# A change to a kernel

A Trainium2 kernel in Tile for eight cores. Each change is traced through the code before it is run; then its result is given, and at the end why.

## The inputs

From the reference program:

~~~python
kernel_name = 'mk_decoder_postln_d1_seqx_r8_faa8b7'
~~~

The reference program's inputs, by name, type and shape, before any split over the cores:

~~~text
x: bfloat16 [8, 256, 128]
ctx_1024: bfloat16 [8, 256, 128]
L0_attn_ln_w: bfloat16 [128]
L0_attn_ln_b: bfloat16 [128]
L0_attn_W_in: bfloat16 [128, 580]
L0_attn_dt_bias: bfloat16 [4]
L0_attn_A_log: bfloat16 [4]
L0_attn_D: bfloat16 [4]
L0_attn_rms_w: bfloat16 [256]
L0_attn_W_out: bfloat16 [256, 128]
L0_xattn_Wq: bfloat16 [128, 128]
L0_xattn_bq: bfloat16 [128]
L0_xattn_Wk: bfloat16 [128, 128]
L0_xattn_bk: bfloat16 [128]
L0_xattn_Wv: bfloat16 [128, 128]
L0_xattn_bv: bfloat16 [128]
L0_xattn_Wo: bfloat16 [128, 128]
L0_xattn_bo: bfloat16 [128]
L0_ffn_gate_kernel: bfloat16 [128, 8]
L0_ffn_w0: bfloat16 [8, 128, 512]
L0_ffn_w1: bfloat16 [8, 128, 512]
L0_ffn_wo: bfloat16 [8, 512, 128]
~~~

## The kernel

This version passes the check below.

~~~python
import numpy as np
import ml_dtypes
from concourse import bass, mybir
F32 = mybir.dt.float32
BF16 = mybir.dt.bfloat16
AF = mybir.ActivationFunctionType
ALU = mybir.AluOpType
PSUM = bass.MemoryType.PSUM
def input_shard_spec():
    return {
        "x": (("core_a", "core_b", "hbm"), None, None),
        "ctx_1024": (("core_a", "core_b", "hbm"), None, None),
    }
C_ID, C_SL, C_U, C_NG, C_HM, C_HB, C_TB, C_TC, C_END = 0, 128, 256, 384, 512, 516, 532, 788, 1044
def _consts():
    c = np.zeros((128, C_END), np.float32)
    i = np.arange(128)
    c[:, C_ID:C_ID + 128] = np.eye(128)
    c[:, C_SL:C_SL + 128] = i[:, None] > i[None, :]
    c[:, C_U:C_U + 128] = i[:, None] <= i[None, :]
    c[:, C_NG:C_NG + 128] = -30000.0 * (i[:, None] > i[None, :])
    t = np.arange(256, dtype=np.float32)
    inv = (1.0 / 10000.0 ** (np.arange(0, 16, 2, dtype=np.float32) / 16.0)).astype(np.float32)
    ang = t[None, :] * inv[:, None]
    cos = np.ones((32, 256), np.float32)
    sin = np.zeros((32, 256), np.float32)
    cos[0:16:2] = np.cos(ang)
    cos[1:16:2] = np.cos(ang)
    sin[0:16:2] = -np.sin(ang)
    sin[1:16:2] = np.sin(ang)
    c[:, C_TB:C_TB + 256] = 0.5 * np.concatenate([cos, sin, cos, sin], 0)
    c[:, C_TC:C_TC + 256] = 0.5 * np.concatenate([cos, cos, sin, sin], 0)
    for j in range(4):
        c[:, C_HM + j] = ((i // 8) % 4) == j
    c[:, C_HB:C_HB + 16] = (i[:, None] // 8) == np.arange(16)[None, :]
    return c.astype(ml_dtypes.bfloat16)
def kernel(tc, ins, outs):
    nc = tc.nc
    V, S, G, T, SP = nc.vector, nc.scalar, nc.gpsimd, nc.tensor, nc.sync
    out = outs[0]
    ctab = nc.inline_tensor(_consts(), name="ktab")
    with tc.sbuf_pool(name="sb", bufs=1) as sb:
        def st(shape, dt, name):
            return sb.tile(shape, dt, name=name)
        _ms = tc.manual_schedule()
        _ms.__enter__()
        x_sb = st([128, 2, 128], BF16, "x_sb")
        cst = st([128, C_END], BF16, "cst")
        WX = st([128, 580], BF16, "WX")
        lnw = st([128, 1], BF16, "lnw")
        lnb = st([128, 1], BF16, "lnb")
        brow = st([128, 260], BF16, "brow")
        e0 = st([128, 128], BF16, "e0")
        alog = st([128, 4], BF16, "alog")
        dsk = st([128, 4], BF16, "dsk")
        ctx = st([128, 2, 128], BF16, "ctx")
        wr = st([128, 4, 128], BF16, "wr")
        bq = st([128, 1], BF16, "bq")
        bk = st([128, 1], BF16, "bk")
        boc = st([128, 1], BF16, "boc")
        rmsw = st([128, 2], BF16, "rmsw")
        wout = st([128, 2, 128], BF16, "wout")
        gate = st([128, 8], BF16, "gate")
        w0 = st([128, 8, 512], BF16, "w0")
        w1 = st([128, 8, 512], BF16, "w1")
        wo = st([128, 8, 4, 128], BF16, "wo")
        def col(v):
            return v[:].rearrange("(p a) -> p a", a=1)
        def row(v):
            return v[:].rearrange("(a p) -> a p", a=1)
        V.memset(brow[:], 0.0)
        SP.dma_start(out=x_sb[:], in_=ins["x"][0].rearrange("(t p) d -> p t d", p=128))
        S.dma_start(out=WX[:], in_=ins["L0_attn_W_in"][:, :])
        SP.dma_start(out=cst[:, 0:C_TB], in_=ctab[:, 0:C_TB])
        S.dma_start(out=alog[:], in_=ins["L0_attn_A_log"][:].partition_broadcast(128))
        SP.dma_start(out=lnw[:], in_=col(ins["L0_attn_ln_w"]))
        S.dma_start(out=lnb[:], in_=col(ins["L0_attn_ln_b"]))
        SP.dma_start(out=brow[0:1, 0:4], in_=row(ins["L0_attn_dt_bias"]))
        SP.dma_start(out=cst[:, C_TB:], in_=ctab[:, C_TB:])
        SP.dma_start(out=dsk[:], in_=ins["L0_attn_D"][:].partition_broadcast(128))
        SP.dma_start(out=ctx[:], in_=ins["ctx_1024"][0].rearrange("(t p) d -> p t d", p=128))
        for i, nm in enumerate(("Wk", "Wv", "Wq", "Wo")):
            SP.dma_start(out=wr[:, i, :], in_=ins["L0_xattn_" + nm][:, :])
        SP.dma_start(out=wout[:], in_=ins["L0_attn_W_out"][:, :].rearrange("(c p) d -> p c d", p=128))
        SP.dma_start(out=rmsw[:], in_=ins["L0_attn_rms_w"][:].rearrange("(c p) -> p c", p=128))
        SP.dma_start(out=bk[:], in_=col(ins["L0_xattn_bk"]))
        SP.dma_start(out=brow[0:1, 4:132], in_=row(ins["L0_xattn_bv"]))
        SP.dma_start(out=bq[:], in_=col(ins["L0_xattn_bq"]))
        SP.dma_start(out=gate[:], in_=ins["L0_ffn_gate_kernel"][:, :])
        SP.dma_start(out=brow[0:1, 132:260], in_=row(ins["L0_xattn_bo"]))
        SP.dma_start(out=boc[:], in_=col(ins["L0_xattn_bo"]))
        for q in range(4):
            e2 = slice(2 * q, 2 * q + 2)
            SP.dma_start(out=w0[:, e2, :], in_=ins["L0_ffn_w0"][e2].rearrange("e d f -> d e f"))
            SP.dma_start(out=w1[:, e2, :], in_=ins["L0_ffn_w1"][e2].rearrange("e d f -> d e f"))
            SP.dma_start(out=wo[:, e2], in_=ins["L0_ffn_wo"][e2].rearrange("e (p c) d -> p e c d", p=128))
        ident = cst[:, C_ID:C_ID + 128]
        SLm = cst[:, C_SL:C_SL + 128]
        Um = cst[:, C_U:C_U + 128]
        NGm = cst[:, C_NG:C_NG + 128]
        ones = st([128, 128], BF16, "ones")
        V.memset(ones[:], 1.0)
        wz = st([128, 512], BF16, "wz")
        V.memset(wz[:], 0.0)
        nhalf = st([128, 2], F32, "nhalf")
        V.memset(nhalf[:], -0.5)
        ebase = st([128, 4], F32, "ebase")
        V.memset(ebase[:], float(np.float32(np.e)))
        V.memset(e0[:], 0.0)
        V.memset(e0[0:1, :], 1.0)
        mean1 = st([128, 128], BF16, "mean1")
        V.memset(mean1[:], 1.0 / 128)
        Vx = st([128, 2, 16, 9], BF16, "Vx")
        G.memset(Vx[:], 1.0)
        warm = st([128, 4], F32, "warm")
        S.activation(out=warm[:, 0:1], in_=nhalf[:, 0:1], func=AF.Softplus)
        def powh(dst, src):
            G.tensor_tensor(out=dst, in0=src, in1=nhalf[:, 0:dst.shape[1]], op=ALU.pow)
        bsts = {}
        def ln_a(src, eps, nm):
            bst = st([128, 6], F32, nm + "_st")
            mv = st([128, 2], F32, nm + "_mv")
            rs = st([128, 1], F32, nm + "_rs")
            V.bn_stats(out=bst[:], in_=src)
            V.bn_aggr(out=mv[:], in_=bst[:])
            V.tensor_scalar(out=rs[:], in0=mv[:, 1:2], scalar1=eps, scalar2=None, op0=ALU.add)
            powh(rs[:], rs[:])
            return mv, rs
        def norm(dst, src, mv, rs):
            V.tensor_scalar(out=dst, in0=src, scalar1=mv[:, 0:1], scalar2=rs[:], op0=ALU.subtract, op1=ALU.mult)
        OT = st([128, 2, 128], BF16, "OT")
        QT = st([128, 2, 128], BF16, "QT")
        Kx = st([128, 4, 256], BF16, "Kx")
        x1b = st([128, 2, 128], BF16, "x1b")
        y1 = st([128, 2, 128], F32, "y1")
        wT = st([128, 4, 128], BF16, "wT")
        Gc = st([128, 8], F32, "Gc")
        Gcb = st([128, 8], BF16, "Gcb")
        WG = st([128, 8], BF16, "WG")
        lgx = st([128, 2, 8], F32, "lgx")
        y1T = st([128, 2, 128], F32, "y1T")
        mv2, rs2 = [None, None], [None, None]
        isq8 = float(1.0 / np.sqrt(np.float32(8.0)))
        with tc.psum_pool(name="pP", bufs=1) as pP, tc.sbuf_pool(name="mw", bufs=4) as mw:
            pools = {}
            pAm = tc.psum_pool(name="pA", bufs=1)
            pools["a"] = pAm.__enter__()
            def ps(bank, shape, dt=F32, name="p"):
                return (pools["a"] if bank in "ABCD" else pP).tile(shape, dt, tag="bank" + bank, name=name)
            hTp = ps("A", [128, 256], BF16, "hTp")
            dtp = ps("B", [128, 2, 4], F32, "dtp")
            bcp = ps("C", [128, 2, 256], F32, "bcp")
            xp = ps("D", [128, 2, 256], F32, "xp")
            zp = ps("E", [128, 2, 256], F32, "zp")
            sg = [None, None, ps("F", [128, 4, 128], F32, "sg2")]
            def pe_warm(bank, n):
                w_ = ps(bank, [128, 512], F32, "wup")
                for _ in range(n):
                    T.matmul(w_[:], lhsT=ones[:], rhs=wz[:], start=True, stop=True)
            pe_warm("H", 8)
            bst = st([128, 2, 6], F32, "l1_st")
            mv1 = st([128, 2, 2], F32, "l1_mv")
            rs1 = st([128, 2], F32, "l1_rs")
            for t in range(2):
                V.bn_stats(out=bst[:, t, :], in_=x_sb[:, t, :])
            for t in range(2):
                V.bn_aggr(out=mv1[:, t, :], in_=bst[:, t, :])
            V.tensor_scalar(out=rs1[:], in0=mv1[:, :, 1], scalar1=1e-6, scalar2=None, op0=ALU.add)
            powh(rs1[:], rs1[:])
            aneg = st([128, 4], F32, "aneg")
            G.tensor_tensor(out=aneg[:], in0=ebase[:], in1=alog[:], op=ALU.pow)
            b_lhs = st([128, 2, 128], BF16, "b_lhs")
            for i in range(2):
                wsl = WX[:, 512 + 32 * i:544 + 32 * i]
                pr = wsl.rearrange("p (a b) -> p a b", b=2)
                if i == 0:
                    dst = b_lhs[:, 0, :].rearrange("p (r s k) -> p s r k", r=2, s=2)
                else:
                    dst = b_lhs[:, 1, :].rearrange("p (s r k) -> p s r k", r=2, s=2)
                V.tensor_copy(out=dst[:, 0], in_=wsl.unsqueeze(1).to_broadcast([128, 2, 32]))
                dsw = dst[:, 1].rearrange("p r (a b) -> p r a b", b=2)
                for b in range(2):
                    V.tensor_copy(out=dsw[:, :, :, b], in_=pr[:, :, 1 - b].unsqueeze(1).to_broadcast([128, 2, 16]))
            x2x = st([128, 2, 128], F32, "x2x")
            S.activation(out=x2x[:], in_=x_sb[:], func=AF.Copy, scale=2.0)
            xn = st([128, 2, 128], BF16, "xn")
            hT = st([128, 256], BF16, "hT")
            for t in range(2):
                V.tensor_scalar(out=xn[:, t, :], in0=x_sb[:, t, :], scalar1=mv1[:, t, 0:1], scalar2=rs1[:, t:t + 1],
                                op0=ALU.subtract, op1=ALU.mult)
                T.transpose(hTp[:, t * 128:(t + 1) * 128], xn[:, t, :], ident)
            V.tensor_scalar(out=hT[:], in0=hTp[:], scalar1=lnw[:], scalar2=lnb[:], op0=ALU.mult, op1=ALU.add)
            sg[0] = ps("A", [128, 4, 128], F32, "sg0")
            for t in range(2):
                T.matmul(dtp[:, t, :], lhsT=hT[:, t * 128:(t + 1) * 128], rhs=WX[:, 576:580], start=True, stop=False)
                T.matmul(dtp[:, t, :], lhsT=e0[:], rhs=brow[:, 0:4], start=False, stop=True)
            for i in range(2):
                T.matmul(bcp[:, i, :], lhsT=b_lhs[:, i, :], rhs=hT[:], start=True, stop=True)
            for t in range(2):
                T.matmul(xp[:, t, :], lhsT=hT[:, t * 128:(t + 1) * 128], rhs=WX[:, 256:512], start=True, stop=True)
            for c in range(2):
                T.matmul(zp[:, c, :], lhsT=WX[:, c * 128:(c + 1) * 128], rhs=hT[:], start=True, stop=True)
            dt = st([128, 2, 4], F32, "dt")
            S.activation(out=dt[:], in_=dtp[:], func=AF.Softplus)
            S.activation(out=warm[:, 1:2], in_=nhalf[:, 0:1], func=AF.Exp)
            sg[1] = ps("B", [128, 4, 128], F32, "sg1")
            ab = st([128, 2, 4], BF16, "ab")
            V.scalar_tensor_tensor(out=ab[:], in0=dt[:], scalar=-1.0, in1=aneg[:].unsqueeze(1).to_broadcast([128, 2, 4]),
                                   op0=ALU.mult, op1=ALU.mult)
            AU = st([128, 2, 4, 128], BF16, "AU")
            for t in range(2):
                V.tensor_tensor(out=AU[:, t], in0=Um.unsqueeze(1).to_broadcast([128, 4, 128]),
                                in1=ab[:, t, :].unsqueeze(2).to_broadcast([128, 4, 128]), op=ALU.mult)
            dth = st([128, 2, 4], F32, "dth")
            V.tensor_scalar(out=dth[:], in0=dt[:], scalar1=0.5, scalar2=None, op0=ALU.mult)
            idD = st([128, 4, 128], BF16, "idD")
            dskf = st([128, 4], F32, "dskf")
            G.tensor_scalar(out=dskf[:], in0=dsk[:], scalar1=0.5, scalar2=None, op0=ALU.mult)
            for h in range(4):
                G.tensor_scalar(out=idD[:, h, :], in0=ident, scalar1=dskf[:, h:h + 1], scalar2=None, op0=ALU.mult)
            woutw = st([128, 2, 128], BF16, "woutw")
            for c in range(2):
                G.tensor_scalar(out=woutw[:, c, :], in0=wout[:, c, :], scalar1=rmsw[:, c:c + 1], scalar2=16.0,
                                op0=ALU.mult, op1=ALU.mult)
            hmf = st([128, 4], F32, "hmf")
            bkm = st([128, 4], F32, "bkm")
            G.tensor_copy(out=hmf[:], in_=cst[:, C_HM:C_HM + 4])
            G.tensor_scalar(out=bkm[:], in0=hmf[:], scalar1=bk[:], scalar2=None, op0=ALU.mult)
            identf = st([128, 128], F32, "identf")
            G.tensor_copy(out=identf[:], in_=ident)
            for i in range(2):
                T.matmul(sg[i][:], lhsT=ident, rhs=NGm.unsqueeze(1).to_broadcast([128, 4, 128]), start=True, stop=False)
                T.matmul(sg[i][:], lhsT=SLm, rhs=AU[:, i], start=False, stop=True)
            tb = st([128, 2, 256], BF16, "tb")
            S.activation(out=tb[:], in_=bcp[:], func=AF.Tanh, scale=0.5)
            PBC = st([128, 2, 256], BF16, "PBC")
            V.scalar_tensor_tensor(out=PBC[:], in0=tb[:], scalar=1.0, in1=bcp[:], op0=ALU.add, op1=ALU.mult)
            V.tensor_tensor(out=PBC[:], in0=PBC[:], in1=cst[:, C_TB:C_TB + 512].rearrange("p (a b) -> p a b", a=2), op=ALU.mult)
            gp = ps("C", [128, 3, 128], F32, "gp")
            T.matmul(gp[:, 0, :], lhsT=PBC[:, 0, 0:128], rhs=PBC[:, 1, 0:128], start=True, stop=True)
            T.matmul(gp[:, 1, :], lhsT=PBC[:, 0, 128:256], rhs=PBC[:, 1, 128:256], start=True, stop=True)
            T.matmul(gp[:, 2, :], lhsT=PBC[:, 0, 0:128], rhs=PBC[:, 1, 128:256], start=True, stop=True)
            T.matmul(sg[2][:], lhsT=SLm, rhs=ab[:, 0, :].unsqueeze(2).to_broadcast([128, 4, 128]), start=True, stop=False)
            T.matmul(sg[2][:], lhsT=ones[:], rhs=AU[:, 1], start=False, stop=True)
            pe_warm("A", 2)
            tx = st([128, 2, 256], BF16, "tx")
            tz = st([128, 2, 256], BF16, "tz")
            sz = st([128, 2, 256], BF16, "sz")
            Px = st([128, 2, 256], BF16, "Px")
            Xc = st([128, 2, 256], BF16, "Xc")
            L = st([128, 3, 4, 128], BF16, "L")
            M = st([128, 3, 4, 128], BF16, "M")
            gs = st([128, 2, 128], BF16, "gs")
            S.activation(out=L[:, 0], in_=sg[0][:], func=AF.Exp)
            S.activation(out=tx[:], in_=xp[:], func=AF.Tanh, scale=0.5)
            S.activation(out=tz[:], in_=zp[:], func=AF.Tanh, scale=0.5)
            S.activation(out=L[:, 1], in_=sg[1][:], func=AF.Exp)
            def mkP(t):
                V.scalar_tensor_tensor(out=Px[:, t], in0=tx[:, t], scalar=1.0, in1=xp[:, t], op0=ALU.add, op1=ALU.mult)
                G.tensor_tensor(out=Xc[:, t].rearrange("p (h d) -> p h d", h=4), in0=Px[:, t].rearrange("p (h d) -> p h d", h=4),
                                in1=dth[:, t, :].unsqueeze(2).to_broadcast([128, 4, 64]), op=ALU.mult)
            def mkM(i):
                g_ = gp[:, 0, :] if i == 0 else gs[:, i - 1, :]
                V.tensor_tensor(out=M[:, i], in0=L[:, i], in1=g_.unsqueeze(1).to_broadcast([128, 4, 128]), op=ALU.mult)
            def mkz(t):
                s_ = slice(t * 128, t * 128 + 128)
                V.scalar_tensor_tensor(out=sz[:, :, s_], in0=tz[:, :, s_], scalar=1.0, in1=zp[:, :, s_], op0=ALU.add, op1=ALU.mult)
            mkP(0)
            mkM(0)
            S.copy(out=gs[:], in_=gp[:, 1:3, :])
            S.activation(out=L[:, 2], in_=sg[2][:], func=AF.Exp)
            mkz(0)
            mkP(1)
            wTp = ps("G", [128, 4, 128], BF16, "wTp")
            for i in range(4):
                T.transpose(wTp[:, i, :], wr[:, i, :], ident)
            S.copy(out=wT[:], in_=wTp[:])
            yz = st([128, 2, 2, 128], BF16, "yz")
            sq = st([128, 2, 2, 128], BF16, "sq")
            x1T = st([128, 2, 128], BF16, "x1T")
            yp, op_, ss_, rr = [None] * 2, [None] * 2, [None] * 2, [None] * 2
            def ystage(lt):
                yp[lt] = ps("AF"[lt], [128, 2, 128], F32, f"yp{lt}")
                for h in range(4):
                    dst = yp[lt][64 * (h % 2):64 * (h % 2) + 64, h // 2, :]
                    hs = slice(h * 64, h * 64 + 64)
                    T.matmul(dst, lhsT=Px[:, lt, hs], rhs=idD[:, h, :], start=True, stop=False)
                    if lt == 0:
                        T.matmul(dst, lhsT=Xc[:, 0, hs], rhs=M[:, 0, h, :], start=False, stop=True)
                    else:
                        T.matmul(dst, lhsT=Xc[:, 1, hs], rhs=M[:, 1, h, :], start=False, stop=False)
                        T.matmul(dst, lhsT=Xc[:, 0, hs], rhs=M[:, 2, h, :], start=False, stop=True)
            def yzstage(lt):
                V.tensor_tensor(out=yz[:, lt], in0=sz[:, :, lt * 128:(lt + 1) * 128], in1=yp[lt][:], op=ALU.mult)
                V.tensor_tensor(out=sq[:, lt], in0=yz[:, lt], in1=yz[:, lt], op=ALU.mult)
                ss_[lt] = ps("CA"[lt], [128, 1], F32, f"ss{lt}")
                op_[lt] = ps("BG"[lt], [128, 128], F32, f"op{lt}")
                for c in range(2):
                    T.matmul(ss_[lt][:], lhsT=sq[:, lt, c, :], rhs=ones[:, 0:1], start=(c == 0), stop=(c == 1))
                for c in range(2):
                    T.matmul(op_[lt][:, 0:128], lhsT=yz[:, lt, c, :], rhs=woutw[:, c, :], start=(c == 0), stop=(c == 1))
            def rms(lt):
                rr[lt] = st([128, 1], F32, f"rr{lt}")
                V.tensor_scalar(out=rr[lt][:], in0=ss_[lt][:], scalar1=4e-6 * 256, scalar2=None, op0=ALU.add)
                powh(rr[lt][:], rr[lt][:])
            def y1stage(lt):
                V.scalar_tensor_tensor(out=y1[:, lt, :], in0=op_[lt][:, 0:128], scalar=rr[lt][:], in1=x2x[:, lt, :],
                                       op0=ALU.mult, op1=ALU.add)
            def ln2(lt):
                mv2[lt], rs2[lt] = ln_a(y1[:, lt, :], 1e-5, f"l2{lt}")
            def x1norm(lt):
                norm(x1b[:, lt, :], y1[:, lt, :], mv2[lt], rs2[lt])
            def x1stage(lt):
                x1Tp = ps("AG"[lt], [128, 128], BF16, f"x1Tp{lt}")
                T.transpose(x1Tp[:], x1b[:, lt, :], ident)
                V.tensor_copy(out=x1T[:, lt], in_=x1Tp[:])
            def qstage(lt):
                qp = ps("BG"[lt], [128, 128], F32, f"qp{lt}")
                T.matmul(qp[:], lhsT=wT[:, 2, :], rhs=x1T[:, lt], start=True, stop=True)
                V.tensor_scalar(out=QT[:, lt], in0=qp[:], scalar1=bq[:], scalar2=None, op0=ALU.add)
            ystage(0)
            cTp = ps("H", [128, 256], BF16, "cTp")
            cT = st([128, 256], BF16, "cT")
            for t in range(2):
                T.transpose(cTp[:, t * 128:(t + 1) * 128], ctx[:, t, :], ident)
            S.copy(out=cT[:], in_=cTp[:])
            yzstage(0)
            mkM(1)
            rms(0)
            mkM(2)
            ystage(1)
            mkz(1)
            kp = ps("C", [128, 256], F32, "kp")
            T.matmul(kp[:], lhsT=wT[:, 0, :], rhs=cT[:], start=True, stop=True)
            vp = ps("D", [128, 2, 128], F32, "vp")
            for t in range(2):
                T.matmul(vp[:, t, :], lhsT=cT[:, t * 128:(t + 1) * 128], rhs=wT[:, 1, :], start=True, stop=False)
                T.matmul(vp[:, t, :], lhsT=e0[:], rhs=brow[:, 4:132], start=False, stop=True)
            for j in range(4):
                S.activation(out=Kx[:, j, :], in_=kp[:], func=AF.Identity, scale=hmf[:, j:j + 1], bias=bkm[:, j:j + 1])
            S.copy(out=Vx[:, :, :, 0:8], in_=vp[:].rearrange("p t (h d) -> p t h d", h=16))
            def router_xa(t):
                y1Tp = ps("H", [128, 128], F32, f"y1Tp{t}")
                T.transpose(y1Tp[:], y1[:, t, :], identf[:])
                V.tensor_copy(out=y1T[:, t, :], in_=y1Tp[:])
            def router_xb(t):
                lgp = ps("H", [128, 8], F32, f"lgp{t}")
                T.matmul(lgp[:], lhsT=y1T[:, t, :], rhs=Gc[:], start=True, stop=True)
                V.tensor_scalar(out=lgx[:, t, :], in0=lgp[:], scalar1=rs2[t][:], scalar2=None, op0=ALU.mult)
            y1stage(0)
            ln2(0)
            gm = ps("H", [128, 32], F32, "gm")
            T.matmul(gm[:, 0:8], lhsT=mean1[:], rhs=gate[:], start=True, stop=True)
            pe_warm("E", 2)
            yzstage(1)
            pe_warm("E", 3)
            x1norm(0)
            rms(1)
            x1stage(0)
            pe_warm("E", 1)
            y1stage(1)
            qstage(0)
            pe_warm("E", 1)
            ln2(1)
            V.tensor_tensor(out=Gc[:], in0=gate[:], in1=gm[:, 0:8], op=ALU.subtract)
            V.tensor_copy(out=Gcb[:], in_=Gc[:])
            pAm.__exit__(None, None, None)
            res = st([128, 2, 128], BF16, "res")
            gcount = [0]
            def pg(shape, dt=F32, name="g"):
                gcount[0] += 1
                return ps("GH"[gcount[0] % 2], shape, dt, name)
            xT = st([128, 2, 128], BF16, "xT")
            xe = st([128, 2, 8, 128], BF16, "xe")
            sps, pts, os_ = {}, {}, {}
            def s_unit(u):
                t, jj, gg = u // 4, (u // 2) % 2, u % 2
                sps[u] = pools["s"].tile([128, 2, 2, 2, 128], F32, tag="s", bufs=2, name="sp")
                for ji in range(2):
                    for kt in range(2):
                        for gi in range(2):
                            g, j = 2 * gg + gi, 2 * jj + ji
                            T.matmul(sps[u][:, gi, ji, kt, :], lhsT=Kx[32 * g:32 * g + 32, j, kt * 128:(kt + 1) * 128],
                                     rhs=QT[32 * g:32 * g + 32, t, :], start=True, stop=True)
            def e_unit(u):
                pts[u] = mw.tile([128, 2, 2, 2, 128], BF16, tag="pt", name="pt")
                S.activation(out=pts[u][:], in_=sps[u][:], func=AF.Exp, scale=isq8)
            on = {}
            def o_unit(u):
                t, jj, gg = u // 4, (u // 2) % 2, u % 2
                if u % 4 == 0:
                    on[t] = ps("EF"[t], [128, 16, 9], F32, f"on{t}")
                for gi in range(2):
                    for ji in range(2):
                        h = 4 * (2 * gg + gi) + 2 * jj + ji
                        for kt in range(2):
                            T.matmul(on[t][:, h, :], lhsT=pts[u][:, gi, ji, kt, :], rhs=Vx[:, kt, h, :],
                                     start=(kt == 0), stop=(kt == 1))
            R = {}
            def r0(t):
                rec = st([128, 16], F32, f"rec{t}")
                V.reciprocal(out=rec[:], in_=on[t][:, :, 8])
                at = R[t, "at"] = st([128, 16, 8], BF16, f"at{t}")
                V.tensor_tensor(out=at[:], in0=on[t][:, :, 0:8], in1=rec[:].unsqueeze(2).to_broadcast([128, 16, 8]), op=ALU.mult)
                R[t, "oTp"] = pg([128, 128], BF16, "oTp")
            def r0t(t):
                oTp, at = R[t, "oTp"], R[t, "at"]
                T.transpose(oTp[:], at[:].rearrange("p h d -> p (h d)"), ident)
            def r0c(t):
                V.tensor_copy(out=OT[:, t, :], in_=R[t, "oTp"][:])
            def r1(t):
                ap_ = R[t, "ap"] = pg([128, 136], F32, "ap")
                T.matmul(ap_[:, 0:128], lhsT=ident, rhs=x1b[:, t, :], start=True, stop=False)
                T.matmul(ap_[:, 0:128], lhsT=e0[:], rhs=brow[:, 132:260], start=False, stop=False)
                T.matmul(ap_[:, 0:128], lhsT=OT[:, t, :], rhs=wT[:, 3, :], start=False, stop=True)
                T.matmul(ap_[:, 128:136], lhsT=boc[:].to_broadcast([128, 128]), rhs=Gcb[:], start=True, stop=False)
                T.matmul(ap_[:, 128:136], lhsT=OT[:, t, :], rhs=WG[:], start=False, stop=True)
            def r2(t):
                ap_ = R[t, "ap"]
                R[t, "ln"] = ln_a(ap_[:, 0:128], 1e-5, f"l3{t}")
                lgs = R[t, "lgs"] = st([128, 8], F32, f"lgs{t}")
                V.tensor_tensor(out=lgs[:], in0=lgx[:, t, :], in1=ap_[:, 128:136], op=ALU.add)
                m8 = st([128, 8], F32, f"m8{t}")
                V.max(out=m8[:], in_=lgs[:])
                nb = R[t, "nb"] = st([128, 1], F32, f"nb{t}")
                V.tensor_scalar(out=nb[:], in0=m8[:, 0:1], scalar1=m8[:, 1:2], scalar2=0.5, op0=ALU.add, op1=ALU.mult)
                mk = R[t, "mk"] = st([128, 8], F32, f"mk{t}")
                V.tensor_scalar(out=mk[:], in0=lgs[:], scalar1=m8[:, 1:2], scalar2=0.5, op0=ALU.is_ge, op1=ALU.mult)
            def r3(t):
                mv3, rs3 = R[t, "ln"]
                d8 = R[t, "d8"] = st([128, 8], F32, f"d8{t}")
                V.tensor_scalar(out=d8[:], in0=R[t, "lgs"][:], scalar1=R[t, "nb"][:], scalar2=rs3[:], op0=ALU.subtract, op1=ALU.mult)
                x2b = R[t, "x2b"] = st([128, 128], BF16, f"x2b{t}")
                norm(x2b[:], R[t, "ap"][:, 0:128], mv3, rs3)
            def r3b(t):
                xTp = R[t, "xTp"] = pg([128, 128], BF16, "xTp")
                T.transpose(xTp[:], R[t, "x2b"][:], ident)
            def r3c(t):
                V.tensor_copy(out=xT[:, t, :], in_=R[t, "xTp"][:])
            def r3t(t):
                tg = R[t, "tg"] = st([128, 8], F32, f"tg{t}")
                S.activation(out=tg[:], in_=R[t, "d8"][:], func=AF.Tanh)
            def r4(t):
                cb = R[t, "cb"] = st([128, 8], BF16, f"cb{t}")
                V.scalar_tensor_tensor(out=cb[:], in0=R[t, "tg"][:], scalar=1.0, in1=R[t, "mk"][:], op0=ALU.add, op1=ALU.mult)
            def r5(t, hf):
                cbp = pg([128, 4, 128], F32, "cbp")
                for e in range(4):
                    T.matmul(cbp[:, e, :], lhsT=R[t, "cb"][:, 4 * hf + e:4 * hf + e + 1].to_broadcast([128, 128]), rhs=ident,
                             start=True, stop=True)
                R[t, "cbp", hf] = cbp
            def r6(t, hf):
                V.tensor_tensor(out=xe[:, t, 4 * hf:4 * hf + 4, :], in0=xT[:, t, :].unsqueeze(1).to_broadcast([128, 4, 128]),
                                in1=R[t, "cbp", hf][:], op=ALU.mult)
            def acc_start(t):
                R[t, "acc"] = ps("EF"[t], [128, 128], F32, f"moe{t}")
                T.matmul(R[t, "acc"][:], lhsT=ident, rhs=R[t, "x2b"][:], start=True, stop=False)
            H = {}
            done = [0, 0]
            OFF = (1, 4, 6, 9, 12)
            def h_warm(n):
                for _ in range(n):
                    hw = pools["h"].tile([128, 512], F32, tag="h", bufs=4, name="hw")
                    T.matmul(hw[:], lhsT=ones[:], rhs=wz[:], start=True, stop=True)
            def m_h1(u):
                t, e = u // 8, u % 8
                H[u, 1] = pools["h"].tile([128, 512], F32, tag="h", bufs=4, name="h1")
                for c in range(4):
                    T.matmul(H[u, 1][:, c * 128:(c + 1) * 128], lhsT=w0[:, e, c::4], rhs=xT[:, t, :], start=True, stop=True)
            def m_h2(u):
                t, e = u // 8, u % 8
                H[u, 2] = pools["h"].tile([128, 512], F32, tag="h", bufs=4, name="h2")
                for c in range(4):
                    T.matmul(H[u, 2][:, c * 128:(c + 1) * 128], lhsT=w1[:, e, c::4], rhs=xe[:, t, e, :], start=True, stop=True)
            def m_silu(u):
                sl = H[u, "sl"] = mw.tile([128, 512], BF16, tag="sl", name="sl")
                S.activation(out=sl[:], in_=H[u, 1][:], func=AF.Silu)
            def m_mul(u):
                it = H[u, "it"] = mw.tile([128, 512], BF16, tag="it", name="it")
                if u in OFF:
                    h2s = mw.tile([128, 512], BF16, tag="h2s", bufs=2, name="h2s")
                    S.copy(out=h2s[:], in_=H[u, 2][:])
                    G.tensor_tensor(out=it[:], in0=H[u, "sl"][:], in1=h2s[:], op=ALU.mult)
                else:
                    V.tensor_tensor(out=it[:], in0=H[u, "sl"][:], in1=H[u, 2][:], op=ALU.mult)
            def m_wo(u):
                t, e = u // 8, u % 8
                for c in range(4):
                    T.matmul(R[t, "acc"][:], lhsT=H[u, "it"][:, c * 128:(c + 1) * 128], rhs=wo[:, e, c, :],
                             start=False, stop=(done[t] == 7 and c == 3))
                done[t] += 1
            def fin_a(t):
                R[t, "ln4"] = ln_a(R[t, "acc"][:], 1e-5, f"l4{t}")
            def fin_b(t):
                norm(res[:, t, :], R[t, "acc"][:], *R[t, "ln4"])
            pSm = tc.psum_pool(name="pS", bufs=1, reuse_waits="tile")
            pools["s"] = pSm.__enter__()
            s_unit(0)
            s_unit(1)
            T.matmul(gm[:, 8:16], lhsT=wr[:, 3, :], rhs=Gcb[:], start=True, stop=True)
            V.tensor_copy(out=WG[:], in_=gm[:, 8:16])
            router_xa(0)
            pe_warm("F", 1)
            x1norm(1)
            e_unit(0)
            s_unit(2)
            x1stage(1)
            o_unit(0)
            e_unit(1)
            qstage(1)
            pe_warm("F", 1)
            s_unit(3)
            o_unit(1)
            pe_warm("F", 1)
            e_unit(2)
            s_unit(4)
            o_unit(2)
            router_xb(0)
            pe_warm("F", 1)
            e_unit(3)
            s_unit(5)
            o_unit(3)
            r0(0)
            router_xa(1)
            pe_warm("F", 1)
            e_unit(4)
            s_unit(6)
            r0t(0)
            r0c(0)
            pe_warm("F", 1)
            o_unit(4)
            r1(0)
            r2(0)
            e_unit(5)
            s_unit(7)
            o_unit(5)
            router_xb(1)
            pe_warm("E", 2)
            r3(0)
            e_unit(6)
            o_unit(6)
            pe_warm("E", 1)
            r3b(0)
            r3c(0)
            e_unit(7)
            pe_warm("E", 1)
            S.activation(out=warm[:, 2:3], in_=nhalf[:, 0:1], func=AF.Silu)
            o_unit(7)
            r0(1)
            pe_warm("E", 1)
            r0t(1)
            r0c(1)
            pSm.__exit__(None, None, None)
            pHm = tc.psum_pool(name="pH", bufs=1, reuse_waits="tile")
            pools["h"] = pHm.__enter__()
            r3t(0)
            m_h1(0)
            r1(1)
            m_h1(1)
            r2(1)
            r4(0)
            r5(0, 0)
            r6(0, 0)
            r3(1)
            acc_start(0)
            m_h2(0)
            r5(0, 1)
            r3b(1)
            r6(0, 1)
            r3c(1)
            side = {1: lambda: (r3t(1), r4(1)), 3: lambda: (r5(1, 0), r6(1, 0)),
                    4: lambda: (r5(1, 1), r6(1, 1)), 5: lambda: acc_start(1)}
            pend = []
            for u in range(16):
                if u + 1 < 16:
                    m_h2(u + 1)
                if u + 2 < 16:
                    m_h1(u + 2)
                m_silu(u)
                m_mul(u)
                pend.append((u + (3 if u in OFF else 1), u))
                for due, v in sorted(pend):
                    if due <= u:
                        m_wo(v)
                        pend.remove((due, v))
                        if v // 8 == 0 and done[0] == 8:
                            fin_a(0)
                            side[u + 1] = lambda: fin_b(0)
                if u in side:
                    side[u]()
            for due, v in sorted(pend):
                m_wo(v)
            fin_a(1)
            fin_b(1)
            pHm.__exit__(None, None, None)
        every = [st([128, 8, 128], BF16, f"every{t}") for t in range(2)]
        _ms.__exit__(None, None, None)
        with tc.collective(replica_groups=[list(range(8))], shared_outs=[every[0][:], every[1][:]], sems=2) as cc:
            incs = []
            for t in range(2):
                incs.append(cc.remote_dma_broadcast_einops(every[t][:], res[:, t, :], remote_sem=cc.sems[t],
                                                           repeat="R p d -> S p R d"))
            for t in range(2):
                cc.wait_inc(cc.sems[t], incs[t], acquire=[every[t][:]])
        for t in range(2):
            nc.sync.dma_start(out=out[:, t * 128:(t + 1) * 128, :].rearrange("r p d -> p r d"), in_=every[t][:])
~~~

## The check

Each version is built for the chip and then run in the instruction-level simulator with its race detector on. The run must end, and the outputs must be finite and agree with the reference within bounds. A version can fail by a data race, a semaphore race, a deadlock, NaN or inf, wrong values, a read of memory that it has not written, or a refusal by the build. The simulator fills memory that was never written with NaN and refuses most reads of bytes that still belong to an earlier tile. Tile gives a tile its slot at its first write; tiles of one tag take their slots in the order in which the code first writes them, while other ready work may be reordered; a deadlock over slots is found when the kernel is built.

## Change 1, to the kernel above

~~~diff
--- before.py
+++ after.py
@@ -129,7 +129,12 @@
         def norm(dst, src, mv, rs):
             V.tensor_scalar(out=dst, in0=src, scalar1=mv[:, 0:1], scalar2=rs[:], op0=ALU.subtract, op1=ALU.mult)
         OT = st([128, 2, 128], BF16, "OT")
-        QT = st([128, 2, 128], BF16, "QT")
+        QT = st([128, 2, 4, 128], BF16, "QT")
+        G.memset(QT[:, 0], 0.0)
+        gmask = st([128, 4], BF16, "gmask")
+        G.memset(gmask[:], 0.0)
+        for g in range(4):
+            G.memset(gmask[32 * g:32 * g + 32, g:g + 1], 1.0)
         Kx = st([128, 4, 256], BF16, "Kx")
         x1b = st([128, 2, 128], BF16, "x1b")
         y1 = st([128, 2, 128], F32, "y1")
@@ -317,7 +322,16 @@
             def qstage(lt):
                 qp = ps("BG"[lt], [128, 128], F32, f"qp{lt}")
                 T.matmul(qp[:], lhsT=wT[:, 2, :], rhs=x1T[:, lt], start=True, stop=True)
-                V.tensor_scalar(out=QT[:, lt], in0=qp[:], scalar1=bq[:], scalar2=None, op0=ALU.add)
+                if lt == 0:
+                    for g in range(4):
+                        rs_ = slice(32 * g, 32 * g + 32)
+                        if g % 2 == 0:
+                            V.tensor_scalar(out=QT[rs_, 0, g, :], in0=qp[rs_, :], scalar1=bq[rs_, :], scalar2=None, op0=ALU.add)
+                        else:
+                            S.activation(out=QT[rs_, 0, g, :], in_=qp[rs_, :], func=AF.Identity, bias=bq[rs_, :])
+                else:
+                    V.scalar_tensor_tensor(out=QT[:, 1], in0=qp[:].unsqueeze(1).to_broadcast([128, 4, 128]), scalar=bq[:],
+                                           in1=gmask[:].unsqueeze(2).to_broadcast([128, 4, 128]), op0=ALU.add, op1=ALU.mult)
             ystage(0)
             cTp = ps("H", [128, 256], BF16, "cTp")
             cT = st([128, 256], BF16, "cT")
@@ -378,10 +392,8 @@
                 sps[u] = pools["s"].tile([128, 2, 2, 2, 128], F32, tag="s", bufs=2, name="sp")
                 for ji in range(2):
                     for kt in range(2):
-                        for gi in range(2):
-                            g, j = 2 * gg + gi, 2 * jj + ji
-                            T.matmul(sps[u][:, gi, ji, kt, :], lhsT=Kx[32 * g:32 * g + 32, j, kt * 128:(kt + 1) * 128],
-                                     rhs=QT[32 * g:32 * g + 32, t, :], start=True, stop=True)
+                        T.matmul(sps[u][:, ji, kt], lhsT=Kx[:, 2 * jj + ji, kt * 128:(kt + 1) * 128],
+                                 rhs=QT[:, t, 2 * gg:2 * gg + 2, :], start=True, stop=True)
             def e_unit(u):
                 pts[u] = mw.tile([128, 2, 2, 2, 128], BF16, tag="pt", name="pt")
                 S.activation(out=pts[u][:], in_=sps[u][:], func=AF.Exp, scale=isq8)
@@ -394,7 +406,7 @@
                     for ji in range(2):
                         h = 4 * (2 * gg + gi) + 2 * jj + ji
                         for kt in range(2):
-                            T.matmul(on[t][:, h, :], lhsT=pts[u][:, gi, ji, kt, :], rhs=Vx[:, kt, h, :],
+                            T.matmul(on[t][:, h, :], lhsT=pts[u][:, ji, kt, gi, :], rhs=Vx[:, kt, h, :],
                                      start=(kt == 0), stop=(kt == 1))
             R = {}
             def r0(t):
@@ -409,7 +421,7 @@
             def r0c(t):
                 V.tensor_copy(out=OT[:, t, :], in_=R[t, "oTp"][:])
             def r1(t):
-                ap_ = R[t, "ap"] = pg([128, 136], F32, "ap")
+                ap_ = R[t, "ap"] = pg([128, 136], F32, "ap") if t == 0 else ps("F", [128, 136], F32, "ap")
                 T.matmul(ap_[:, 0:128], lhsT=ident, rhs=x1b[:, t, :], start=True, stop=False)
                 T.matmul(ap_[:, 0:128], lhsT=e0[:], rhs=brow[:, 132:260], start=False, stop=False)
                 T.matmul(ap_[:, 0:128], lhsT=OT[:, t, :], rhs=wT[:, 3, :], start=False, stop=True)
@@ -497,47 +509,41 @@
             pools["s"] = pSm.__enter__()
             s_unit(0)
             s_unit(1)
+            x1norm(1)
             T.matmul(gm[:, 8:16], lhsT=wr[:, 3, :], rhs=Gcb[:], start=True, stop=True)
             V.tensor_copy(out=WG[:], in_=gm[:, 8:16])
             router_xa(0)
-            pe_warm("F", 1)
-            x1norm(1)
             e_unit(0)
             s_unit(2)
             x1stage(1)
             o_unit(0)
             e_unit(1)
+            s_unit(3)
             qstage(1)
-            pe_warm("F", 1)
-            s_unit(3)
             o_unit(1)
-            pe_warm("F", 1)
             e_unit(2)
+            router_xb(0)
+            o_unit(2)
             s_unit(4)
-            o_unit(2)
-            router_xb(0)
-            pe_warm("F", 1)
             e_unit(3)
             s_unit(5)
             o_unit(3)
             r0(0)
             router_xa(1)
-            pe_warm("F", 1)
             e_unit(4)
             s_unit(6)
             r0t(0)
             r0c(0)
-            pe_warm("F", 1)
             o_unit(4)
             r1(0)
             r2(0)
             e_unit(5)
             s_unit(7)
             o_unit(5)
+            r3(0)
             router_xb(1)
-            pe_warm("E", 2)
-            r3(0)
             e_unit(6)
+            pe_warm("E", 1)
             o_unit(6)
             pe_warm("E", 1)
             r3b(0)
@@ -547,28 +553,25 @@
             S.activation(out=warm[:, 2:3], in_=nhalf[:, 0:1], func=AF.Silu)
             o_unit(7)
             r0(1)
-            pe_warm("E", 1)
-            r0t(1)
-            r0c(1)
             pSm.__exit__(None, None, None)
             pHm = tc.psum_pool(name="pH", bufs=1, reuse_waits="tile")
             pools["h"] = pHm.__enter__()
             r3t(0)
             m_h1(0)
+            m_h1(1)
+            r0t(1)
+            pe_warm("E", 1)
+            r0c(1)
+            r4(0)
             r1(1)
-            m_h1(1)
-            r2(1)
-            r4(0)
             r5(0, 0)
             r6(0, 0)
-            r3(1)
             acc_start(0)
             m_h2(0)
+            r2(1)
             r5(0, 1)
-            r3b(1)
             r6(0, 1)
-            r3c(1)
-            side = {1: lambda: (r3t(1), r4(1)), 3: lambda: (r5(1, 0), r6(1, 0)),
+            side = {0: lambda: (r3(1), r3b(1)), 1: lambda: (r3c(1), r3t(1)), 2: lambda: r4(1), 3: lambda: (r5(1, 0), r6(1, 0)),
                     4: lambda: (r5(1, 1), r6(1, 1)), 5: lambda: acc_start(1)}
             pend = []
             for u in range(16):
~~~

### Trace

1. Hunks in order.
 - Setup: `QT` becomes [128,2,4,128] BF16. `G.memset(QT[:, 0], 0.0)` is added, and `gmask` [128,4] is zeroed, then set to 1.0 in four 32-partition blocks.
 - `qstage`: for lt 0, four quadrant writes split between V and S. For lt 1, one `scalar_tensor_tensor` masked by `gmask`. `qp` stays in bank B (lt 0) or G (lt 1).
 - `s_unit`: full 128-row contraction, output `sps[u][:, ji, kt]`, moving operand `QT[:, t, 2*gg:2*gg+2, :]`.
 - `o_unit`: reads `pts[u][:, ji, kt, gi, :]`.
 - `r1`: t=1 takes bank F instead of a `pg` slot.
 - Attention schedule: warm matmuls in F removed; `x1norm(1)`, `s_unit`, `qstage(1)`, `router_xb` and `r3(0)` moved.
 - Tail schedule: `r0t(1)`, `r0c(1)`, `r1(1)`, `r2(1)`, `r3(1)`, `r3b(1)`, `r3c(1)` moved, some into `side`.

2. Do the scores keep their value? `Kx[:, j]` is `kp*hmf_j + bkm_j`, and both factors vanish unless (row//8)%4 == j. Slot g of `QT` is nonzero only in rows 32g..32g+31. The product over 128 rows therefore keeps rows of group g with residue j, the eight rows of head 4g+j. The old code reached the same rows by slicing 32 partitions. `o_unit` uses h = 4*(2*gg+gi)+2*jj+ji, with g = 2*gg+gi and j = 2*jj+ji. The axes (ji, kt, gi) agree between writer and reader, and `e_unit` copies the whole tile in one layout.

3. Are all `QT` bytes written? Slot t=0 has 16 (g, quadrant) blocks: the memset writes all, and the four writes `QT[rs_, 0, g, :]` overwrite the diagonal. The memset is traced before `qstage(0)`, so the write-after-write between G and V/S is tracked and given a wait. Slot t=1 is written whole by `out=QT[:, 1]`, and off-diagonal blocks are a finite number times zero. All of `Kx` is written for four j by the S loop. No NaN can enter through 0 × unwritten data.

4. Matmul geometry. An `sp` tile is 1024 fp32 per partition, two banks. `[:, ji, kt]` is 256 fp32 = 1024 bytes at offset ji*2048 + kt*1024, so each output lies in one bank. Two `start=True` matmuls share a bank (kt 0, 1), each complete alone. The second clears bits, not data, and nothing accumulates afterwards. The moving operand has 256 columns, under 512. All matmuls use the full rows, so different row tiles no longer occur here.

5. Operand legality in `qstage`. V at g=0 and g=2 reads PSUM at partitions 0 and 64, with `bq` and output starting at the same partitions. Only one tensor input exists, so the two-SBUF-input hang condition does not arise. For lt 1, `in0` is PSUM, `in1` is SBUF at partition 0 and the pointer scalar is SBUF at partition 0; one PSUM tensor is allowed.
 S at g=1 and g=3 takes `bias=bq[rs_, :]`, a BF16 pointer, where the earlier activation used F32 `bkm`. Would BF16 be refused? The Trainium skill's page "ScalarE: Activation LUTs" gives bias as an immediate or per-partition pointer and states no fp32-only rule. The printed code does turn `hmf` into F32, but that tile serves as a scale and as a factor of `bkm`. The point remains a small open risk.

6. Do V and S collide on bank B while reading `qp`? V reads quadrants 0 and 2, S reads 1 and 3. The Trainium skill's page "PSUM — Partial Sum Buffer" states that different quadrants of one bank may be accessed together, and Tile orders same-bank pairs anyway. No conflict follows.

7. `gmask` blocks on G: a full memset, then [32g, 32g+32) × column g. Each later memset stays on partitions whose core also served the first, and Tile tracks the overlap. Starts are 0, 32, 64, 96. Column g is 1 in rows of group g, matching slot g.

8. `s` slots, two buffers. s0 and s1 are free at once. s2 follows e0; s3 follows e1; s4 follows e2; s5 follows e3; s6 follows e4; s7 follows e5. `QT[:, 1]` is first read by s4, and `qstage(1)` stands before `o_unit(1)`, well ahead. `pt` has four buffers: `e_unit(4)` reuses the tile of u=0, whose `o_unit(0)` came earlier. `e_unit(7)` needs `o_unit(3)`, also earlier.

9. Bank G and H order with the new count. `pg` calls: oTp0 (1, H), ap0 (2, G), xTp0 (3, H), oTp1 (4, G), cbp(0,0) (5, H), cbp(0,1) (6, G), xTp1 (7, H), cbp(1,0) (8, G), cbp(1,1) (9, H).
 H first writes: gm, y1Tp0, lgp0, y1Tp1, oTp0, lgp1, xTp0, cbp(0,0), xTp1, cbp(1,1). Readers all precede the next writer: `r0c(0)` before `router_xb(1)`, `r3c(0)` before `r5(0, 0)`, `r6(0, 0)` before `r3b(1)` in side 0, `r3c(1)` in side 1 before side 4.
 G: x1Tp1, qp1, ap0, oTp1, cbp(0,1), cbp(1,0). ap0 is last read by `r3(0)`, before `r0t(1)`; `r0c(1)` precedes `r5(0, 1)`; `r6(0, 1)` precedes side 3. No cycle.

10. Banks E and F. F: yp1 (read in `yzstage(1)`), on1 from `o_unit(4)` (read in `r0(1)`), ap1 from `r1(1)` (read in `r2(1)` and `r3(1)`, side 0), moe1 in side 5. E: on0 is read in `r0(0)` before the first later `pe_warm("E", 1)`; warm tiles have no readers; `acc_start(0)` follows the last one. Each release stands before the next write.

11. `h` slots, four. First writes: h1(0), h1(1), h2(0), h2(1), h1(2), h2(2), h1(3). h1(2) at u=0 is queued on T ahead of `m_silu(0)`, which frees h1(0). Silu(0) waits only for h1(0) and earlier S work, so it proceeds. At u=1, h2(2) and h1(3) need two more releases: silu(1), which depends on h1(1), gives one, and mul(0), whose V predecessors `r2(1)` and `r6(0, 1)` depend on T work issued before the loop, gives another. The new `r3b(1)` sits on T after h1(2) and waits for `r3(1)`, behind mul(0) on V; no dependence returns to T.

12. Late `t=1` data. d8 exists after side 0; `r3t(1)` runs in side 1; `r4(1)` in side 2; cb is used in sides 3 and 4. `xT[:, 1]` is written in side 1 and first read by m_h1(8) at u=6. `xe[:, 1]` is written in sides 3 and 4 and read by m_h2(8) at u=7. acc1 starts in side 5, and m_wo(8) occurs at u=9. At u=9 unit 6 finishes acc0, so `fin_b(0)` goes to side 10, a free key. A middle trip, u=5, issues h2(6) and h1(7), both t=0.

13. Earlier moves. `x1norm(1)` needs `mv2[1]` and `rs2[1]`, set by `ln2(1)` before the pool exit. `r1(0)` needs WG, whose copy still comes earlier. `r4(0)` has tg from `r3t(0)` and mk from `r2(0)`. QT grows by 1536 bytes per partition, small against the SBUF budget.

14. Weighing: no race, cycle, unwritten read or index slip was found. The riskiest new access is the full-height matmul over `QT[:, t, 2*gg:2*gg+2, :]`, closed by `G.memset(QT[:, 0], 0.0)` and the `gmask` product. The BF16 activation bias is the residual doubt. The forecast is that the version passes.

Verdict before the run: it passes the check (chance of passing: 84 in 100).

### Result

The version passed the check.

## Why change 1 passed

A near version deadlocked:

~~~text
concourse.bass_interp.DeadlockException: Deadlock detected!
Tile cbp_682 (needed by I-683, InstMatmult from kernel.py::461) is waiting for a slot of tag 'bankH' of pool 'pP' (bufs=1); all of that tag's slots are held by ap_646.
If the tiles on a line above must be live at the same time, raise bufs= for their tag or give some of them another tag.
Core 0, ins I-684, InstMatmult from kernel.py::461 deadlocked waiting for instruction I-683, InstMatmult from kernel.py::461 to start in instruction I-684
Core 0, ins I-685, InstMatmult from kernel.py::461 deadlocked waiting for instruction I-684, InstMatmult from kernel.py::461 to start in instruction I-685
[cut]
~~~

From that version to this one:

~~~diff
--- before.py
+++ after.py
@@ -422,5 +422,5 @@
                 V.tensor_copy(out=OT[:, t, :], in_=R[t, "oTp"][:])
             def r1(t):
-                ap_ = R[t, "ap"] = pg([128, 136], F32, "ap")
+                ap_ = R[t, "ap"] = pg([128, 136], F32, "ap") if t == 0 else ps("F", [128, 136], F32, "ap")
                 T.matmul(ap_[:, 0:128], lhsT=ident, rhs=x1b[:, t, :], start=True, stop=False)
                 T.matmul(ap_[:, 0:128], lhsT=e0[:], rhs=brow[:, 132:260], start=False, stop=False)
@@ -561,4 +561,5 @@
             m_h1(1)
             r0t(1)
+            pe_warm("E", 1)
             r0c(1)
             r4(0)
@@ -567,5 +568,4 @@
             r6(0, 0)
             acc_start(0)
-            pe_warm("F", 1)
             m_h2(0)
             r2(1)
~~~

The tightest place is the life of `ap` for t=1. `r3(1)` reads it last, in side 0, behind `r6(0, 1)` on V. `r6(0, 1)` needs the `cbp` tile that `r5(0, 1)` writes.

In the near version `r1(1)` drew from `pg`. Its draws run oTp0 H, ap0 G, xTp0 H, oTp1 G, ap1 H, `cbp` G, `cbp` H. The second `cbp` (cbp_682) therefore wanted bank H while ap_646 held it; ap0 drew G, so ap_646 is ap1. That tile could be freed only after `r3(1)`, which waits behind `r6(0, 1)`, which needs that same `cbp`. The message names this pair of tiles and the tag 'bankH'.

Here `ps("F", [128, 136], F32, "ap")` takes ap1 out of the count. `r5(0, 1)` becomes draw 6, bank G, last held by oTp1, which `r0c(1)` has read. F was freed for ap1 by `r0(1)` and, after ap1, is next written in side 5, behind `r3(1)`. Removing `pe_warm("F", 1)` before `m_h2(0)` matters too: by the same slot rule it would have waited on ap1 ahead of `r5(0, 1)` on the tensor queue (not run).

The rule, from the message: a tile whose tag's slots are all held waits until one is released. The kernel before the change also drew ap1 from `pg`, but ran `r3(1)` before `r5(0, 1)`.

The trace in hindsight. The forecast was right. Steps 9 and 10 decide it: nine `pg` draws with `cbp(0,1) (6, G)`, and ap1 alone in F between on1 and moe1. Both recount correctly, though step 14 named the full-height matmul as the riskiest access instead of this bank move.

Step 7 is false in "Each later memset stays on partitions whose core also served the first": cores count from the operand's start partition, so partitions 32 to 47 fall to core 2 in the full memset and to core 0 in the block starting at 32. Order there rests on a wait that Tile adds; the pass does not settle it for a chip.

Step 12 is false where it says that `xT[:, 1]` is first read by m_h1(8) at u=6: `r6(1, 0)` in side 3 already reads it as `in0=xT[:, t, :]`. The slip is harmless, because `r3c(1)` writes it in side 1.

The result settles step 5's doubt for build and simulator: the BF16 bias `bq[rs_, :]` is accepted.

To carry over. When reads of a tile are moved later in a hand-ordered schedule with one-slot bank tags, recount which bank each rotating allocation gets, and check that every tile's last reader does not queue behind work that needs the next tile of that tag.
